# A change to a kernel

A Trainium2 kernel in raw Bass. Each change is traced through the code before it is run; then its result is given, and at the end why.

## The inputs

From the reference program:

~~~python
kernel_name = 'mk_adj_resnorm_d1_adj_r2_607cfe'
_drawn_inputs = setup_inputs
def setup_inputs(seed: int=0):
    np.random.seed(seed)
    _w = jnp.asarray
    def _rec_inputs():
        import jax
        import jax.numpy as jnp
        _gk = jax.random.key(seed)
        x = -0.0002928 + 1 * jax.random.normal(jax.random.fold_in(_gk, 1), (16, 512, 256), jnp.float32)
        _a = jax.random.bernoulli(jax.random.fold_in(_gk, 2), 0.0078125, (16, 512, 512))
        _a = jnp.logical_or(_a, jnp.eye(512, dtype=bool))
        adj = _a.astype(jnp.int32)
        return (x, adj)
    x, adj = _rec_inputs()
    def _L0_gnn_setup():
        import jax, jax.numpy as jnp
        import numpy as np
        B, N, D = (8, 512, 256)
        NH = 8
        DK = D // NH
        key = jax.random.key(seed)
        ks = jax.random.split(key, 6)
        x = jax.random.normal(ks[0], (B, N, D), dtype=jnp.float32)
        adj = jax.random.randint(ks[1], (B, N, N), 0, 2, dtype=jnp.int32)
        adj = jnp.maximum(adj, jnp.eye(N, dtype=jnp.int32)[None])
        s = 1.0 / np.sqrt(D)
        Wq = jax.random.normal(ks[2], (D, D), dtype=jnp.float32) * s
        Wk = jax.random.normal(ks[3], (D, D), dtype=jnp.float32) * s
        Wv = jax.random.normal(ks[4], (D, D), dtype=jnp.float32) * s
        Wo = jax.random.normal(ks[5], (D, D), dtype=jnp.float32) * s
        return {'x': x, 'adj': adj, 'Wq': Wq, 'Wk': Wk, 'Wv': Wv, 'Wo': Wo}
    _L0_gnn_all = _L0_gnn_setup()
    _L0_gnn_in = {k: v for k, v in _L0_gnn_all.items() if k in ('Wq', 'Wk', 'Wv', 'Wo')}
    del _L0_gnn_all
    return {'x': x, 'adj': adj, 'L0_gnn_Wq': _L0_gnn_in['Wq'], 'L0_gnn_Wk': _L0_gnn_in['Wk'], 'L0_gnn_Wv': _L0_gnn_in['Wv'], 'L0_gnn_Wo': _L0_gnn_in['Wo']}
def setup_inputs(seed=0):
    import zlib
    import numpy as np
    out = dict(_drawn_inputs(seed))
    spreads = {}
    factors = {}
    for name, (base, spread) in spreads.items():
        noise = np.random.default_rng([zlib.crc32(name.encode()), seed]).standard_normal(out[name].shape)
        drawn = base * np.exp(spread * noise) if base else spread * noise
        out[name] = jnp.asarray(drawn.astype(out[name].dtype))
    for name, factor in factors.items():
        out[name] = (out[name] * factor).astype(out[name].dtype)
    return out
~~~

## The kernel

This version passes the check below.

~~~python
from contextlib import ExitStack
import concourse.bass as bass
from concourse import mybir
F32 = mybir.dt.float32
F32R = mybir.dt.float32r
BF16 = mybir.dt.bfloat16
I32 = mybir.dt.int32
ALU = mybir.AluOpType
ACT = mybir.ActivationFunctionType
B, N, D, H = 16, 512, 256, 8
DK = D // H
P = 128
NT = N // P
KT = D // P
HG = P // DK
G = H // HG
TILES = H * NT
ROWS = 3 * DK
SCALE = 1.0 / float(DK) ** 0.5
MASKED = -1.0e30
EPS = 1e-5
PACKS = 6 * HG * 16
FIRST, LAST = -3, B
LOOP_FROM, LOOP_TO = 2, B - 4
class Batch:
    def __init__(self, off, j=None, low=0):
        self.off, self.j, self.low = off, j, low
    def plus(self, n):
        return Batch(self.off + n, self.j, self.low)
    @property
    def parity(self):
        return self.off % 2
    @property
    def exists(self):
        return self.j is not None or 0 <= self.off < B
    def count(self, per_batch, k):
        if self.j is None:
            return self.off * per_batch + k
        assert 2 * self.low * per_batch + self.off * per_batch + k > 0
        return self.j * (2 * per_batch) + (self.off * per_batch + k)
    def count_of_parity(self, per_batch, k):
        if self.j is None:
            return (self.off // 2) * per_batch + k
        assert (self.low + self.off // 2) * per_batch + k > 0
        return self.j * per_batch + ((self.off // 2) * per_batch + k)
    @property
    def index(self):
        return self.off if self.j is None else self.j * 2 + self.off
def wait(eng, sem, value):
    if not isinstance(value, int) or value > 0:
        eng.wait_ge(sem, value)
def wait_apart(eng, sem, value, passed):
    if not isinstance(value, int) or value > 0:
        eng.wait_ge(sem, value).then_inc(passed, 1)
def run_periods(eng, period):
    for b in range(FIRST, LOOP_FROM):
        period(Batch(b))
    with eng.Fori(LOOP_FROM // 2, LOOP_TO // 2) as j:
        for off in range(2):
            period(Batch(off, j, LOOP_FROM // 2))
    for b in range(LOOP_TO, LAST + 1):
        period(Batch(b))
SHORT = [
    (0, 1, "x_t", 0, 2), (0, 3, "x_t", 1, 2),
    (1, 1, "max_t", 1, 0), (1, 3, "qk", 0, 2),
    (2, 1, "qk", 1, 2),
    (3, 1, "qk", 2, 2), (3, 3, "qk", 3, 2),
    (4, 1, "out", 0, -1), (4, 3, "out", 1, -1),
    (5, 1, "max_t", 0, 1), (5, 3, "mask_t", 0, 1),
    (6, 1, "mask_t", 1, 1),
    (7, 1, "v", 0, 1), (7, 3, "v", 1, 1),
]
def graph_attention(nc, x, adj, wq, wk, wv, wo, out):
    with ExitStack() as ctx:
        def sb(name, shape, dt):
            return ctx.enter_context(nc.sbuf_tensor(name, shape, dt))
        def psum(name):
            return ctx.enter_context(nc.psum_tensor(name, [P, 512], F32))
        def sem(name):
            return ctx.enter_context(nc.semaphore(name))
        w_sb = {n: sb(f"w_{n}", [P, KT, D], F32) for n in "qkvo"}
        ident = sb("ident", [P, P], F32)
        ident_bf = sb("ident_bf", [P, P], BF16)
        ones = sb("ones", [P, DK], F32)
        minus_half = sb("minus_half", [P, NT], F32)
        x_in = sb("x_in", [P, NT, D], F32)
        adj_in = sb("adj_in", [P, NT // 2, N], I32)
        y = sb("y", [P, NT, D], F32)
        mask = [sb(f"mask{p}", [P, NT, N], BF16) for p in range(2)]
        mask_t = [sb(f"mask_t{p}", [P, NT, N], BF16) for p in range(2)]
        x_t = [sb(f"x_t{p}", [P, KT, N], F32) for p in range(2)]
        hi = [[sb(f"hi_{n}{g}", [P, N], F32R) for g in range(G)] for n in "qk"]
        lo = [[sb(f"lo_{n}{g}", [P, N], F32R) for g in range(G)] for n in "qk"]
        q_pack = [sb(f"q_pack{p}", [P, H, N], F32R) for p in range(2)]
        k_pack = [sb(f"k_pack{p}", [P, H, N], F32R) for p in range(2)]
        v_sb = [sb(f"v_sb{p}", [P, NT, D], F32) for p in range(2)]
        row_max = [sb(f"row_max{p}", [P, NT, H], F32) for p in range(2)]
        neg_max_hi = sb("neg_max_hi", [HG, N], F32R)
        neg_max_lo = sb("neg_max_lo", [HG, N], F32R)
        probs_t = sb("probs_t", [P, H - 1, NT, N], F32)
        probs_sum = sb("probs_sum", [P, HG, N], F32)
        inv_den = sb("inv_den", [P, N], F32)
        attn_t = [sb(f"attn_t{g}", [P, N], F32) for g in range(G)]
        stats = sb("stats", [P, NT, 6], F32)
        mean_var = sb("mean_var", [P, NT, 2], F32)
        var_eps = sb("var_eps", [P, NT], F32)
        rstd = sb("rstd", [P, NT], F32)
        ps_s = [psum(f"ps_s{i}") for i in range(2)]
        ps_st = [psum(f"ps_st{i}") for i in range(2)]
        ps_pv = psum("ps_pv")
        ps_den = psum("ps_den")
        ps_short = [psum(f"ps_short{i}") for i in range(2)]
        w_loaded = sem("w_loaded")
        x_loaded = sem("x_loaded")
        adj_loaded = sem("adj_loaded")
        residual_loaded = sem("residual_loaded")
        packs_laid = [[sem(f"packs_laid{p}{g}") for g in range(G)] for p in range(2)]
        max_laid = [[sem(f"max_laid{p}{g}") for g in range(G)] for p in range(2)]
        out_stored = sem("out_stored")
        x_t_ready = sem("x_t_ready")
        qk_ready = sem("qk_ready")
        max_t_ready = sem("max_t_ready")
        mask_t_ready = sem("mask_t_ready")
        v_ready = sem("v_ready")
        out_ready = sem("out_ready")
        scores_ready = sem("scores_ready")
        scores_t_ready = sem("scores_t_ready")
        den_ready = sem("den_ready")
        pv_ready = sem("pv_ready")
        x_t_copied = sem("x_t_copied")
        hi_copied = sem("hi_copied")
        max_hi_copied = sem("max_hi_copied")
        mask_t_copied = sem("mask_t_copied")
        v_copied = sem("v_copied")
        probs_ready = sem("probs_ready")
        consts_made = sem("consts_made")
        mask_made = sem("mask_made")
        lo_copied = sem("lo_copied")
        max_lo_copied = sem("max_lo_copied")
        max_done = sem("max_done")
        inv_den_made = sem("inv_den_made")
        attn_ready = sem("attn_ready")
        residual_added = sem("residual_added")
        stats_made = sem("stats_made")
        mean_var_made = sem("mean_var_made")
        var_eps_made = sem("var_eps_made")
        normed = sem("normed")
        dve_passed = sem("dve_passed")
        sp_passed = sem("sp_passed")
        zeroed = sem("zeroed")
        idents_made = sem("idents_made")
        partly_summed = sem("partly_summed")
        probs_summed = sem("probs_summed")
        rstd_made = sem("rstd_made")
        def buffer_of(h):
            return h if h < H - 1 else HG - 1
        x_v = x.rearrange("b (t p) d -> b p t d", p=P)
        adj_v = adj.rearrange("b (t p) m -> b p t m", p=P)
        out_v = out.rearrange("b (t p) d -> b p t d", p=P)
        SHORT_READ = {"x_t": (x_t_copied, 2), "qk": (lo_copied, 4), "max_t": (max_lo_copied, 2),
                      "mask_t": (mask_t_copied, 2), "v": (v_copied, 2), "out": (residual_added, 2)}
        def wait_short_bank(eng, b, i):
            while True:
                i -= 2
                if i < 0:
                    b, i = b.plus(-1), i + len(SHORT)
                if b.j is None and b.off < FIRST:
                    return
                _, _, job, part, rel = SHORT[i]
                if b.plus(rel).exists:
                    s, per = SHORT_READ[job]
                    wait(eng, s, b.plus(rel).count(per, part + 1))
                    return
        block = ctx.enter_context(nc.Block())
        @block.sync
        def _(sp):
            for n, w in zip("qkvo", (wq, wk, wv, wo)):
                sp.dma_start(w_sb[n][:, :, :], w.rearrange("(k p) n -> p k n", p=P)).then_inc(w_loaded, 16)
            def lay_out(b, prev, h):
                g, r = h // HG, (h % HG) * DK
                if h % HG == 0:
                    wait_apart(sp, lo_copied, b.count(4, 2 * g + 2), sp_passed)
                if prev.exists:
                    wait(sp, scores_t_ready, prev.count(TILES, NT * (h + 1)))
                for pack, srcs in ((q_pack, (hi[0], lo[0], hi[0])), (k_pack, (hi[1], hi[1], lo[1]))):
                    for c, src in enumerate(srcs):
                        sp.dma_start(pack[b.parity][c * DK:(c + 1) * DK, h, :].bitcast(F32),
                                     src[g][r:r + DK, :].bitcast(F32)).then_inc(packs_laid[b.parity][g], 16)
            def load_adj(b, half):
                wait_apart(sp, mask_made, b.count(2, half), sp_passed)
                sp.dma_start(adj_in[:, :, :], adj_v[b.index, :, 2 * half:2 * half + 2, :]).then_inc(adj_loaded, 16)
            def period(b):
                nx, pk, last = b.plus(3), b.plus(2), b.plus(-1)
                if nx.exists:
                    wait_apart(sp, x_t_ready, nx.count(2, 0), sp_passed)
                    sp.dma_start(x_in[:, :, :], x_v[nx.index]).then_inc(x_loaded, 16)
                if last.exists:
                    wait_apart(sp, out_stored, last.count(16, 0), sp_passed)
                    sp.dma_start(y[:, :, :], x_v[last.index]).then_inc(residual_loaded, 16)
                if pk.exists:
                    lay_out(pk, b, 0)
                    load_adj(pk, 1)
                    for h in range(1, HG):
                        lay_out(pk, b, h)
                if nx.exists:
                    load_adj(nx, 0)
                if pk.exists:
                    for h in range(HG, H - 1):
                        lay_out(pk, b, h)
                if last.exists:
                    wait_apart(sp, normed, last.count(1, 1), sp_passed)
                    sp.dma_start(out_v[last.index], y[:, :, :]).then_inc(out_stored, 16)
                if pk.exists:
                    lay_out(pk, b, H - 1)
            run_periods(sp, period)
            sp.wait_ge(out_stored, 16 * B)
        @block.tensor
        def _(pe):
            pe.wait_ge(idents_made, 2)
            pe.wait_ge(consts_made, 1)
            pe.wait_ge(w_loaded, 64)
            def scores(b, h, t):
                if h % HG == 0 and t == 0:
                    wait(pe, packs_laid[b.parity][h // HG], b.count_of_parity(PACKS, PACKS))
                wait(pe, max_done, b.count(TILES, NT * h + t - 1))
                pe.matmul(ps_s[t % 2][:, :], q_pack[b.parity][0:ROWS, h, t * P:(t + 1) * P],
                          k_pack[b.parity][0:ROWS, h, :], start=True, stop=True).then_inc(scores_ready, 1)
            def scores_transposed(b, h, t):
                if h % HG == 0 and t == 0:
                    wait(pe, max_laid[b.parity][h // HG], b.count_of_parity(32, 32))
                if h == 0 and t == 0:
                    wait(pe, mask_t_copied, b.count(2, 2))
                wait(pe, probs_ready, b.count(TILES, NT * h + t - 1))
                pe.matmul(ps_st[t % 2][:, :], k_pack[b.parity][0:ROWS + 2, h, t * P:(t + 1) * P],
                          q_pack[b.parity][0:ROWS + 2, h, :], start=True, stop=False)
                pe.matmul(ps_st[t % 2][:, :], ident_bf[:, :], mask_t[b.parity][:, t, :],
                          start=False, stop=True).then_inc(scores_t_ready, 1)
            def probs_times_v(b, g, t):
                if t == 0:
                    wait(pe, probs_ready, b.count(TILES, NT * HG * (g + 1)))
                    wait(pe, v_copied, b.count(2, 2))
                for i in range(HG):
                    h = g * HG + i
                    mm = pe.matmul(ps_pv[i * DK:(i + 1) * DK, :], v_sb[b.parity][:, t, h * DK:(h + 1) * DK],
                                   probs_t[:, buffer_of(h), t, :], start=(t == 0), stop=(t == NT - 1))
                if t == NT - 1:
                    mm.then_inc(pv_ready, 1)
            def denominators(b, g):
                wait(pe, probs_summed, b.count(H, HG * (g + 1)))
                wait(pe, attn_ready, b.count(2, g))
                for i in range(HG):
                    mm = pe.matmul(ps_den[i * DK:(i + 1) * DK, :], ones[:, :], probs_sum[:, i, :],
                                   start=True, stop=True)
                mm.then_inc(den_ready, 1)
            def x_transposed(b, k, bank):
                pe.wait_ge(x_loaded, b.count(16, 16))
                for t in range(NT):
                    mm = pe.transpose(bank[:, t * P:(t + 1) * P], x_in[:, t, k * P:(k + 1) * P], ident[:, :])
                mm.then_inc(x_t_ready, 1)
            def project_qk(b, u, bank):
                wait(pe, x_t_copied, b.count(2, 2))
                g = u // 2
                for k in range(KT):
                    mm = pe.matmul(bank[:, :], w_sb["qk"[u % 2]][:, k, g * P:(g + 1) * P], x_t[b.parity][:, k, :],
                                   start=(k == 0), stop=(k == KT - 1))
                mm.then_inc(qk_ready, 1)
            def project_v(b, u, bank):
                for t in (2 * u, 2 * u + 1):
                    for k in range(KT):
                        mm = pe.matmul(bank[:, (t % 2) * D:(t % 2 + 1) * D], x_t[b.parity][:, k, t * P:(t + 1) * P],
                                       w_sb["v"][:, k, :], start=(k == 0), stop=(k == KT - 1))
                mm.then_inc(v_ready, 1)
            def max_transposed(b, g, bank):
                wait(pe, max_done, b.count(TILES, NT * HG * (g + 1)))
                for t in range(NT):
                    mm = pe.transpose(bank[0:HG, t * P:(t + 1) * P], row_max[b.parity][:, t, g * HG:(g + 1) * HG],
                                      ident[:, :])
                mm.then_inc(max_t_ready, 1)
            def mask_transposed(b, u, bank):
                wait(pe, mask_made, b.count(2, 2))
                half = bank[:, :].bitcast(BF16)
                for mt in (2 * u, 2 * u + 1):
                    for t in range(NT):
                        at = (mt % 2) * N + t * P
                        mm = pe.transpose(half[:, at:at + P], mask[b.parity][:, t, mt * P:(mt + 1) * P], ident_bf[:, :])
                mm.then_inc(mask_t_ready, 1)
            def project_out(b, u, bank):
                wait(pe, attn_ready, b.count(2, 2))
                for t in (2 * u, 2 * u + 1):
                    for g in range(G):
                        mm = pe.matmul(bank[:, (t % 2) * D:(t % 2 + 1) * D], attn_t[g][:, t * P:(t + 1) * P],
                                       w_sb["o"][:, g, :], start=(g == 0), stop=(g == G - 1))
                mm.then_inc(out_ready, 1)
            jobs = {"x_t": x_transposed, "qk": project_qk, "v": project_v, "max_t": max_transposed,
                    "mask_t": mask_transposed, "out": project_out}
            def period(b):
                for h in range(H):
                    for t in range(NT):
                        if b.exists:
                            scores_transposed(b, h, t)
                        if b.plus(1).exists:
                            scores(b.plus(1), h, t)
                        for i, (slot, after, job, part, rel) in enumerate(SHORT):
                            if (slot, after) == (h, t) and b.plus(rel).exists:
                                wait_short_bank(pe, b, i)
                                jobs[job](b.plus(rel), part, ps_short[i % 2])
                        if t == 2:
                            for slot, pb, g in ((1, b.plus(-1), 1), (5, b, 0)):
                                if pb.exists and h == slot:
                                    denominators(pb, g)
                                    probs_times_v(pb, g, 0)
                                    probs_times_v(pb, g, 1)
                                if pb.exists and h == slot + 1:
                                    probs_times_v(pb, g, 2)
                                    probs_times_v(pb, g, 3)
            run_periods(pe, period)
        @block.scalar
        def _(act):
            def probs(b, h, t):
                if t == 0 and h in (0, HG - 1, H - 1):
                    wait(act, pv_ready, b.count(2, {0: -1, HG - 1: 0, H - 1: 1}[h]))
                act.wait_ge(scores_t_ready, b.count(TILES, NT * h + t + 1))
                act.activation(probs_t[:, buffer_of(h), t, :], ps_st[t % 2][:, :], ACT.Exp,
                               scale=SCALE).then_inc(probs_ready, 1)
            def copy_x_t(b, k, bank):
                wait(act, v_ready, b.count(2, -2))
                act.wait_ge(x_t_ready, b.count(2, k + 1))
                act.copy(x_t[b.parity][:, k, :], bank[:, :]).then_inc(x_t_copied, 1)
            def copy_hi(b, u, bank):
                g, prev = u // 2, b.plus(-1)
                wait(act, packs_laid[prev.parity][g], prev.count_of_parity(PACKS, PACKS))
                act.wait_ge(qk_ready, b.count(4, u + 1))
                act.copy(hi[u % 2][g][:, :], bank[:, :]).then_inc(hi_copied, 1)
            def copy_v(b, u, bank):
                wait(act, pv_ready, b.count(2, -2))
                act.wait_ge(v_ready, b.count(2, u + 1))
                act.copy(v_sb[b.parity][:, 2 * u:2 * u + 2, :],
                         bank[:, :].rearrange("p (t d) -> p t d", t=2)).then_inc(v_copied, 1)
            def copy_max_hi(b, g, bank):
                if g == 1:
                    act.wait_ge(max_laid[b.parity][0], b.count_of_parity(32, 32))
                elif b.plus(-1).exists:
                    act.wait_ge(max_laid[b.plus(-1).parity][1], b.plus(-1).count_of_parity(32, 32))
                act.wait_ge(max_t_ready, b.count(2, g + 1))
                act.mul(neg_max_hi[:, :], bank[0:HG, :], -1.0).then_inc(max_hi_copied, 1)
            def copy_mask_t(b, u, bank):
                wait(act, scores_t_ready, b.count(TILES, -TILES))
                act.wait_ge(mask_t_ready, b.count(2, u + 1))
                act.copy(mask_t[b.parity][:, 2 * u:2 * u + 2, :],
                         bank[:, :].bitcast(BF16).rearrange("p (t n) -> p t n", t=2)).then_inc(mask_t_copied, 1)
            def lay_out_max(b, g):
                act.wait_ge(max_lo_copied, b.count(2, g + 1))
                for r, src in enumerate((neg_max_hi, neg_max_lo)):
                    act.dma_start(q_pack[b.parity][ROWS + r:ROWS + r + 1, g * HG:(g + 1) * HG, :].bitcast(F32),
                                  src[:, :].bitcast(F32)).then_inc(max_laid[b.parity][g], 16)
            jobs = {"x_t": copy_x_t, "qk": copy_hi, "v": copy_v, "max_t": copy_max_hi, "mask_t": copy_mask_t}
            def period(b):
                for h in range(H):
                    for t in range(NT):
                        if b.exists:
                            probs(b, h, t)
                        if (h, t) == (1, 3) and b.exists:
                            lay_out_max(b, 1)
                        if (h, t) == (5, 3) and b.plus(1).exists:
                            lay_out_max(b.plus(1), 0)
                        for i, (slot, after, job, part, rel) in enumerate(SHORT):
                            if (slot, after) == (h, t) and b.plus(rel).exists and job in jobs:
                                jobs[job](b.plus(rel), part, ps_short[i % 2])
            run_periods(act, period)
        @block.vector
        def _(dve):
            for p in range(2):
                dve.memset(k_pack[p][ROWS:P, :, :].bitcast(F32), 1.0)
            dve.memset(minus_half[:, :], -0.5)
            dve.memset(ones[:, :], 1.0).then_inc(consts_made, 1)
            def maximum(b, h, t):
                if h == 0 and t == 0:
                    wait(dve, max_t_ready, b.count(2, -2))
                    dve.wait_ge(mask_made, b.count(2, 2))
                wait_apart(dve, scores_ready, b.count(TILES, NT * h + t + 1), dve_passed)
                dve.tensor_tensor_reduce(ps_s[t % 2][:, :], ps_s[t % 2][:, :], mask[b.parity][:, t, :], 1.0, -3.0e38,
                                         ALU.add, ALU.max, row_max[b.parity][:, t, h:h + 1]).then_inc(max_done, 1)
            def make_mask(b, half):
                if half == 0:
                    wait(dve, mask_t_ready, b.count(2, -2))
                dve.wait_ge(adj_loaded, b.count(32, 16 * half + 16))
                dve.tensor_scalar(mask[b.parity][:, 2 * half:2 * half + 2, :], adj_in[:, :, :], 0, MASKED,
                                  ALU.is_equal, ALU.mult).then_inc(mask_made, 1)
            def copy_lo(b, u, bank):
                dve.wait_ge(hi_copied, b.count(4, u + 1))
                dve.tensor_tensor(lo[u % 2][u // 2][:, :], bank[:, :], hi[u % 2][u // 2][:, :].bitcast(F32),
                                  ALU.subtract).then_inc(lo_copied, 1)
            def copy_max_lo(b, g, bank):
                dve.wait_ge(max_hi_copied, b.count(2, g + 1))
                dve.scalar_tensor_tensor(out=neg_max_lo[:, :], in0=bank[0:HG, :], scalar=-1.0,
                                         in1=neg_max_hi[:, :].bitcast(F32), op0=ALU.mult,
                                         op1=ALU.subtract).then_inc(max_lo_copied, 1)
            def normalise(b, g):
                dve.wait_ge(pv_ready, b.count(2, g + 1))
                dve.reciprocal(inv_den[:, :], ps_den[:, :]).then_inc(inv_den_made, 1)
                wait(dve, out_ready, b.count(2, 0))
                dve.wait_ge(inv_den_made, b.count(2, g + 1))
                dve.scalar_tensor_tensor(out=attn_t[g][:, :], in0=ps_pv[:, :], scalar=0.0, in1=inv_den[:, :],
                                         op0=ALU.max, op1=ALU.mult).then_inc(attn_ready, 1)
            def add_residual(b, u, bank):
                dve.wait_ge(residual_loaded, b.count(16, 16))
                dve.wait_ge(out_ready, b.count(2, u + 1))
                rows = y[:, 2 * u:2 * u + 2, :].rearrange("p t d -> p (t d)")
                dve.tensor_tensor(rows, bank[:, :], rows, ALU.add).then_inc(residual_added, 1)
            def statistics(b, t):
                dve.wait_ge(residual_added, b.count(2, t // 2 + 1))
                dve.bn_stats(stats[:, t, :], y[:, t, :]).then_inc(stats_made, 1)
            def mean_and_variance(b):
                wait_apart(dve, stats_made, b.count(NT, NT), dve_passed)
                for t in range(NT):
                    ins = dve.bn_aggr(mean_var[:, t, :], stats[:, t, :])
                ins.then_inc(mean_var_made, 1)
                dve.wait_ge(mean_var_made, b.count(1, 1))
                dve.tensor_scalar(var_eps[:, :], mean_var[:, :, 1], EPS, None, ALU.add).then_inc(var_eps_made, 1)
            def normalise_rows(b):
                dve.wait_ge(rstd_made, b.count(1, 1))
                for t in range(NT):
                    ins = dve.tensor_scalar(y[:, t, :], y[:, t, :], mean_var[:, t, 0:1],
                                            rstd[:, t:t + 1], ALU.subtract, ALU.mult)
                ins.then_inc(normed, 1)
            jobs = {"qk": copy_lo, "max_t": copy_max_lo, "out": add_residual}
            def period(b):
                last = b.plus(-1)
                for h in range(H):
                    for t in range(NT):
                        if b.plus(1).exists:
                            maximum(b.plus(1), h, t)
                        if h in (1, 3) and t == 2 and b.plus(2).exists:
                            make_mask(b.plus(2), h // 2)
                        if (h, t) == (3, 0) and last.exists:
                            normalise(last, 1)
                        if (h, t) == (7, 0) and b.exists:
                            normalise(b, 0)
                        if h == 5 and last.exists:
                            statistics(last, t)
                        if (h, t) == (6, 0) and last.exists:
                            mean_and_variance(last)
                        if (h, t) == (7, 2) and last.exists:
                            normalise_rows(last)
                        for i, (slot, after, job, part, rel) in enumerate(SHORT):
                            if (slot, after) == (h, t) and b.plus(rel).exists and job in jobs:
                                jobs[job](b.plus(rel), part, ps_short[i % 2])
            run_periods(dve, period)
        @block.gpsimd
        def _(pool):
            for n, idt in enumerate((ident, ident_bf)):
                pool.memset(idt[:, :], 0.0).then_inc(zeroed, 1)
                pool.wait_ge(zeroed, n + 1)
                pool.affine_select(out=idt[:, :], in_=idt[:, :], compare_op=ALU.not_equal, fill=1.0, base=0,
                                   pattern=[[-1, P]], channel_multiplier=1).then_inc(idents_made, 1)
            pool.wait_ge(consts_made, 1)
            def sum_probs(b, h):
                g, i = h // HG, h % HG
                if i == 0:
                    wait(pool, den_ready, b.count(2, g))
                pool.wait_ge(probs_ready, b.count(TILES, NT * (h + 1)))
                total, part = probs_sum[:, i, :], probs_t[:, buffer_of(h), :, :]
                pool.tensor_tensor(total, part[:, 0, :], part[:, 1, :], ALU.add).then_inc(partly_summed, 1)
                pool.wait_ge(partly_summed, b.count(2 * H, 2 * h + 1))
                pool.tensor_tensor(total, total, part[:, 2, :], ALU.add).then_inc(partly_summed, 1)
                pool.wait_ge(partly_summed, b.count(2 * H, 2 * h + 2))
                pool.tensor_tensor(total, total, part[:, 3, :], ALU.add).then_inc(probs_summed, 1)
            def period(b):
                last = b.plus(-1)
                for h in range(H):
                    if b.exists:
                        sum_probs(b, h)
                    if h == 5 and last.exists:
                        pool.wait_ge(var_eps_made, last.count(1, 1))
                        pool.tensor_tensor(rstd[:, :], var_eps[:, :], minus_half[:, :], ALU.pow).then_inc(rstd_made, 1)
            run_periods(pool, period)
def kernel(x, adj, L0_gnn_Wq, L0_gnn_Wk, L0_gnn_Wv, L0_gnn_Wo):
    import numpy as np
    import concourse.bacc as bacc
    from concourse.bass_utils import run_bass_kernel_spmd
    nc = bacc.Bacc("TRN2", target_bir_lowering=False, num_devices=1)
    arrays = {"in_x": x, "in_adj": adj, "in_wq": L0_gnn_Wq, "in_wk": L0_gnn_Wk, "in_wv": L0_gnn_Wv, "in_wo": L0_gnn_Wo}
    arrays = {name: np.ascontiguousarray(a) for name, a in arrays.items()}
    ins = [nc.dram_tensor(name, a.shape, mybir.dt.from_np(a.dtype), kind="ExternalInput").ap()
           for name, a in arrays.items()]
    out = nc.dram_tensor("out", (B, N, D), F32, kind="ExternalOutput").ap()
    graph_attention(nc, *ins, out)
    result = run_bass_kernel_spmd(nc, [arrays], core_ids=[0])
    return result.results[0]["out"]
~~~

## The check

Each version is built for the chip and then run in the instruction-level simulator with its race detector on. The run must end, and the outputs must be finite and agree with the reference within bounds. A version can fail by a data race, a semaphore race, a deadlock, NaN or inf, wrong values, a read of memory that it has not written, or a refusal by the build. The simulator fills memory that was never written with NaN and refuses most reads of bytes that still belong to an earlier tile.

## Change 1, to the kernel above

~~~diff
--- before.py
+++ after.py
@@ -19,7 +19,10 @@
 SCALE = 1.0 / float(DK) ** 0.5
 MASKED = -1.0e30
 EPS = 1e-5
-PACKS = 6 * HG * 16
+PACKS = 6 * 16
+SEEDED = (0, 1, 2, 3)
+AHEAD = 2
+ST_BANKS = 3
 FIRST, LAST = -3, B
 LOOP_FROM, LOOP_TO = 2, B - 4
 class Batch:
@@ -62,11 +65,11 @@
         period(Batch(b))
 SHORT = [
     (0, 1, "x_t", 0, 2), (0, 3, "x_t", 1, 2),
-    (1, 1, "max_t", 1, 0), (1, 3, "qk", 0, 2),
-    (2, 1, "qk", 1, 2),
+    (1, 1, "max_t", 1, 0), (1, 2, "den", 1, -1), (1, 3, "qk", 0, 2),
+    (2, 3, "qk", 1, 2),
     (3, 1, "qk", 2, 2), (3, 3, "qk", 3, 2),
     (4, 1, "out", 0, -1), (4, 3, "out", 1, -1),
-    (5, 1, "max_t", 0, 1), (5, 3, "mask_t", 0, 1),
+    (5, 1, "max_t", 0, 1), (5, 2, "den", 0, 0), (5, 3, "mask_t", 0, 1),
     (6, 1, "mask_t", 1, 1),
     (7, 1, "v", 0, 1), (7, 3, "v", 1, 1),
 ]
@@ -95,8 +98,7 @@
         k_pack = [sb(f"k_pack{p}", [P, H, N], F32R) for p in range(2)]
         v_sb = [sb(f"v_sb{p}", [P, NT, D], F32) for p in range(2)]
         row_max = [sb(f"row_max{p}", [P, NT, H], F32) for p in range(2)]
-        neg_max_hi = sb("neg_max_hi", [HG, N], F32R)
-        neg_max_lo = sb("neg_max_lo", [HG, N], F32R)
+        neg_max = sb("neg_max", [HG, N], F32R)
         probs_t = sb("probs_t", [P, H - 1, NT, N], F32)
         probs_sum = sb("probs_sum", [P, HG, N], F32)
         inv_den = sb("inv_den", [P, N], F32)
@@ -106,9 +108,8 @@
         var_eps = sb("var_eps", [P, NT], F32)
         rstd = sb("rstd", [P, NT], F32)
         ps_s = [psum(f"ps_s{i}") for i in range(2)]
-        ps_st = [psum(f"ps_st{i}") for i in range(2)]
+        ps_st = [psum(f"ps_st{i}") for i in range(ST_BANKS)]
         ps_pv = psum("ps_pv")
-        ps_den = psum("ps_den")
         ps_short = [psum(f"ps_short{i}") for i in range(2)]
         w_loaded = sem("w_loaded")
         x_loaded = sem("x_loaded")
@@ -117,6 +118,7 @@
         packs_laid = [[sem(f"packs_laid{p}{g}") for g in range(G)] for p in range(2)]
         max_laid = [[sem(f"max_laid{p}{g}") for g in range(G)] for p in range(2)]
         out_stored = sem("out_stored")
+        bits_set = sem("bits_set")
         x_t_ready = sem("x_t_ready")
         qk_ready = sem("qk_ready")
         max_t_ready = sem("max_t_ready")
@@ -127,16 +129,16 @@
         scores_t_ready = sem("scores_t_ready")
         den_ready = sem("den_ready")
         pv_ready = sem("pv_ready")
+        mask_seeded = sem("mask_seeded")
         x_t_copied = sem("x_t_copied")
         hi_copied = sem("hi_copied")
-        max_hi_copied = sem("max_hi_copied")
+        max_copied = sem("max_copied")
         mask_t_copied = sem("mask_t_copied")
         v_copied = sem("v_copied")
         probs_ready = sem("probs_ready")
         consts_made = sem("consts_made")
         mask_made = sem("mask_made")
         lo_copied = sem("lo_copied")
-        max_lo_copied = sem("max_lo_copied")
         max_done = sem("max_done")
         inv_den_made = sem("inv_den_made")
         attn_ready = sem("attn_ready")
@@ -154,11 +156,14 @@
         rstd_made = sem("rstd_made")
         def buffer_of(h):
             return h if h < H - 1 else HG - 1
+        def bank_before(n):
+            return n - ST_BANKS if n >= ST_BANKS else (TILES - 1 - (TILES - 1 - n) % ST_BANKS) - TILES
         x_v = x.rearrange("b (t p) d -> b p t d", p=P)
         adj_v = adj.rearrange("b (t p) m -> b p t m", p=P)
         out_v = out.rearrange("b (t p) d -> b p t d", p=P)
-        SHORT_READ = {"x_t": (x_t_copied, 2), "qk": (lo_copied, 4), "max_t": (max_lo_copied, 2),
-                      "mask_t": (mask_t_copied, 2), "v": (v_copied, 2), "out": (residual_added, 2)}
+        SHORT_READ = {"x_t": (x_t_copied, 2), "qk": (lo_copied, 4), "max_t": (max_copied, 2),
+                      "mask_t": (mask_t_copied, 2), "v": (v_copied, 2), "out": (residual_added, 2),
+                      "den": (inv_den_made, 2 * NT)}
         def wait_short_bank(eng, b, i):
             while True:
                 i -= 2
@@ -169,23 +174,22 @@
                 _, _, job, part, rel = SHORT[i]
                 if b.plus(rel).exists:
                     s, per = SHORT_READ[job]
-                    wait(eng, s, b.plus(rel).count(per, part + 1))
+                    each = NT if job == "den" else 1
+                    wait(eng, s, b.plus(rel).count(per, each * (part + 1)))
                     return
         block = ctx.enter_context(nc.Block())
         @block.sync
         def _(sp):
             for n, w in zip("qkvo", (wq, wk, wv, wo)):
                 sp.dma_start(w_sb[n][:, :, :], w.rearrange("(k p) n -> p k n", p=P)).then_inc(w_loaded, 16)
-            def lay_out(b, prev, h):
-                g, r = h // HG, (h % HG) * DK
-                if h % HG == 0:
-                    wait_apart(sp, lo_copied, b.count(4, 2 * g + 2), sp_passed)
+            def lay_out(b, prev, g):
+                wait_apart(sp, lo_copied, b.count(4, 2 * g + 2), sp_passed)
                 if prev.exists:
-                    wait(sp, scores_t_ready, prev.count(TILES, NT * (h + 1)))
+                    wait(sp, scores_t_ready, prev.count(TILES, NT * HG * (g + 1)))
                 for pack, srcs in ((q_pack, (hi[0], lo[0], hi[0])), (k_pack, (hi[1], hi[1], lo[1]))):
                     for c, src in enumerate(srcs):
-                        sp.dma_start(pack[b.parity][c * DK:(c + 1) * DK, h, :].bitcast(F32),
-                                     src[g][r:r + DK, :].bitcast(F32)).then_inc(packs_laid[b.parity][g], 16)
+                        sp.dma_start(pack[b.parity][c * DK:(c + 1) * DK, g * HG:(g + 1) * HG, :].bitcast(F32),
+                                     src[g][:, :].bitcast(F32)).then_inc(packs_laid[b.parity][g], 16)
             def load_adj(b, half):
                 wait_apart(sp, mask_made, b.count(2, half), sp_passed)
                 sp.dma_start(adj_in[:, :, :], adj_v[b.index, :, 2 * half:2 * half + 2, :]).then_inc(adj_loaded, 16)
@@ -198,20 +202,15 @@
                     wait_apart(sp, out_stored, last.count(16, 0), sp_passed)
                     sp.dma_start(y[:, :, :], x_v[last.index]).then_inc(residual_loaded, 16)
                 if pk.exists:
+                    load_adj(pk, 1)
                     lay_out(pk, b, 0)
-                    load_adj(pk, 1)
-                    for h in range(1, HG):
-                        lay_out(pk, b, h)
                 if nx.exists:
                     load_adj(nx, 0)
-                if pk.exists:
-                    for h in range(HG, H - 1):
-                        lay_out(pk, b, h)
                 if last.exists:
                     wait_apart(sp, normed, last.count(1, 1), sp_passed)
                     sp.dma_start(out_v[last.index], y[:, :, :]).then_inc(out_stored, 16)
                 if pk.exists:
-                    lay_out(pk, b, H - 1)
+                    lay_out(pk, b, 1)
             run_periods(sp, period)
             sp.wait_ge(out_stored, 16 * B)
         @block.tensor
@@ -219,6 +218,11 @@
             pe.wait_ge(idents_made, 2)
             pe.wait_ge(consts_made, 1)
             pe.wait_ge(w_loaded, 64)
+            for bank in ps_st:
+                for t in range(NT):
+                    mm = pe.matmul(bank[:, t * P:(t + 1) * P], ident_bf[:, :], ident_bf[:, :], start=(t == 0),
+                                   stop=(t == NT - 1), skip_group_check=True)
+            mm.then_inc(bits_set, 1)
             def scores(b, h, t):
                 if h % HG == 0 and t == 0:
                     wait(pe, packs_laid[b.parity][h // HG], b.count_of_parity(PACKS, PACKS))
@@ -227,29 +231,35 @@
                           k_pack[b.parity][0:ROWS, h, :], start=True, stop=True).then_inc(scores_ready, 1)
             def scores_transposed(b, h, t):
                 if h % HG == 0 and t == 0:
-                    wait(pe, max_laid[b.parity][h // HG], b.count_of_parity(32, 32))
-                if h == 0 and t == 0:
-                    wait(pe, mask_t_copied, b.count(2, 2))
-                wait(pe, probs_ready, b.count(TILES, NT * h + t - 1))
-                pe.matmul(ps_st[t % 2][:, :], k_pack[b.parity][0:ROWS + 2, h, t * P:(t + 1) * P],
-                          q_pack[b.parity][0:ROWS + 2, h, :], start=True, stop=False)
-                pe.matmul(ps_st[t % 2][:, :], ident_bf[:, :], mask_t[b.parity][:, t, :],
-                          start=False, stop=True).then_inc(scores_t_ready, 1)
+                    wait(pe, max_laid[b.parity][h // HG], b.count_of_parity(16, 16))
+                bank, seeded = ps_st[(NT * h + t) % ST_BANKS], t in SEEDED
+                if seeded:
+                    pe.wait_ge(mask_seeded, b.count(len(SEEDED) * H, len(SEEDED) * h + SEEDED.index(t) + 1))
+                else:
+                    if h == 0:
+                        pe.wait_ge(mask_t_copied, b.count(2, 2))
+                    wait(pe, probs_ready, b.count(TILES, bank_before(NT * h + t) + 1))
+                mm = pe.matmul(bank[:, :], k_pack[b.parity][0:ROWS + 1, h, t * P:(t + 1) * P],
+                               q_pack[b.parity][0:ROWS + 1, h, :], start=not seeded, stop=seeded, skip_group_check=True)
+                if not seeded:
+                    mm = pe.matmul(bank[:, :], ident_bf[:, :], mask_t[b.parity][:, t, :], start=False, stop=True,
+                                   skip_group_check=True)
+                mm.then_inc(scores_t_ready, 1)
             def probs_times_v(b, g, t):
                 if t == 0:
                     wait(pe, probs_ready, b.count(TILES, NT * HG * (g + 1)))
                     wait(pe, v_copied, b.count(2, 2))
+                    wait(pe, attn_ready, b.count(2, g))
                 for i in range(HG):
                     h = g * HG + i
                     mm = pe.matmul(ps_pv[i * DK:(i + 1) * DK, :], v_sb[b.parity][:, t, h * DK:(h + 1) * DK],
                                    probs_t[:, buffer_of(h), t, :], start=(t == 0), stop=(t == NT - 1))
                 if t == NT - 1:
                     mm.then_inc(pv_ready, 1)
-            def denominators(b, g):
+            def denominators(b, g, bank):
                 wait(pe, probs_summed, b.count(H, HG * (g + 1)))
-                wait(pe, attn_ready, b.count(2, g))
                 for i in range(HG):
-                    mm = pe.matmul(ps_den[i * DK:(i + 1) * DK, :], ones[:, :], probs_sum[:, i, :],
+                    mm = pe.matmul(bank[i * DK:(i + 1) * DK, :], ones[:, :], probs_sum[:, i, :],
                                    start=True, stop=True)
                 mm.then_inc(den_ready, 1)
             def x_transposed(b, k, bank):
@@ -292,7 +302,7 @@
                                        w_sb["o"][:, g, :], start=(g == 0), stop=(g == G - 1))
                 mm.then_inc(out_ready, 1)
             jobs = {"x_t": x_transposed, "qk": project_qk, "v": project_v, "max_t": max_transposed,
-                    "mask_t": mask_transposed, "out": project_out}
+                    "mask_t": mask_transposed, "out": project_out, "den": denominators}
             def period(b):
                 for h in range(H):
                     for t in range(NT):
@@ -307,7 +317,6 @@
                         if t == 2:
                             for slot, pb, g in ((1, b.plus(-1), 1), (5, b, 0)):
                                 if pb.exists and h == slot:
-                                    denominators(pb, g)
                                     probs_times_v(pb, g, 0)
                                     probs_times_v(pb, g, 1)
                                 if pb.exists and h == slot + 1:
@@ -320,8 +329,15 @@
                 if t == 0 and h in (0, HG - 1, H - 1):
                     wait(act, pv_ready, b.count(2, {0: -1, HG - 1: 0, H - 1: 1}[h]))
                 act.wait_ge(scores_t_ready, b.count(TILES, NT * h + t + 1))
-                act.activation(probs_t[:, buffer_of(h), t, :], ps_st[t % 2][:, :], ACT.Exp,
+                act.activation(probs_t[:, buffer_of(h), t, :], ps_st[(NT * h + t) % ST_BANKS][:, :], ACT.Exp,
                                scale=SCALE).then_inc(probs_ready, 1)
+            def seed(b, n):
+                if n % NT in SEEDED:
+                    if n == 0:
+                        act.wait_ge(bits_set, 1)
+                        act.wait_ge(mask_t_copied, b.count(2, 2))
+                    wait(act, probs_ready, b.count(TILES, bank_before(n) + 1))
+                    act.copy(ps_st[n % ST_BANKS][:, :], mask_t[b.parity][:, n % NT, :]).then_inc(mask_seeded, 1)
             def copy_x_t(b, k, bank):
                 wait(act, v_ready, b.count(2, -2))
                 act.wait_ge(x_t_ready, b.count(2, k + 1))
@@ -336,29 +352,31 @@
                 act.wait_ge(v_ready, b.count(2, u + 1))
                 act.copy(v_sb[b.parity][:, 2 * u:2 * u + 2, :],
                          bank[:, :].rearrange("p (t d) -> p t d", t=2)).then_inc(v_copied, 1)
-            def copy_max_hi(b, g, bank):
+            def copy_max(b, g, bank):
                 if g == 1:
-                    act.wait_ge(max_laid[b.parity][0], b.count_of_parity(32, 32))
+                    act.wait_ge(max_laid[b.parity][0], b.count_of_parity(16, 16))
                 elif b.plus(-1).exists:
-                    act.wait_ge(max_laid[b.plus(-1).parity][1], b.plus(-1).count_of_parity(32, 32))
+                    act.wait_ge(max_laid[b.plus(-1).parity][1], b.plus(-1).count_of_parity(16, 16))
                 act.wait_ge(max_t_ready, b.count(2, g + 1))
-                act.mul(neg_max_hi[:, :], bank[0:HG, :], -1.0).then_inc(max_hi_copied, 1)
+                act.mul(neg_max[:, :], bank[0:HG, :], -1.0).then_inc(max_copied, 1)
             def copy_mask_t(b, u, bank):
                 wait(act, scores_t_ready, b.count(TILES, -TILES))
                 act.wait_ge(mask_t_ready, b.count(2, u + 1))
                 act.copy(mask_t[b.parity][:, 2 * u:2 * u + 2, :],
                          bank[:, :].bitcast(BF16).rearrange("p (t n) -> p t n", t=2)).then_inc(mask_t_copied, 1)
             def lay_out_max(b, g):
-                act.wait_ge(max_lo_copied, b.count(2, g + 1))
-                for r, src in enumerate((neg_max_hi, neg_max_lo)):
-                    act.dma_start(q_pack[b.parity][ROWS + r:ROWS + r + 1, g * HG:(g + 1) * HG, :].bitcast(F32),
-                                  src[:, :].bitcast(F32)).then_inc(max_laid[b.parity][g], 16)
-            jobs = {"x_t": copy_x_t, "qk": copy_hi, "v": copy_v, "max_t": copy_max_hi, "mask_t": copy_mask_t}
+                act.wait_ge(max_copied, b.count(2, g + 1))
+                act.dma_start(q_pack[b.parity][ROWS:ROWS + 1, g * HG:(g + 1) * HG, :].bitcast(F32),
+                              neg_max[:, :].bitcast(F32)).then_inc(max_laid[b.parity][g], 16)
+            jobs = {"x_t": copy_x_t, "qk": copy_hi, "v": copy_v, "max_t": copy_max, "mask_t": copy_mask_t}
             def period(b):
                 for h in range(H):
                     for t in range(NT):
                         if b.exists:
+                            n = NT * h + t
                             probs(b, h, t)
+                            if n + AHEAD < TILES:
+                                seed(b, n + AHEAD)
                         if (h, t) == (1, 3) and b.exists:
                             lay_out_max(b, 1)
                         if (h, t) == (5, 3) and b.plus(1).exists:
@@ -366,6 +384,8 @@
                         for i, (slot, after, job, part, rel) in enumerate(SHORT):
                             if (slot, after) == (h, t) and b.plus(rel).exists and job in jobs:
                                 jobs[job](b.plus(rel), part, ps_short[i % 2])
+                        if b.plus(1).exists and NT * h + t >= TILES - AHEAD:
+                            seed(b.plus(1), NT * h + t + AHEAD - TILES)
             run_periods(act, period)
         @block.vector
         def _(dve):
@@ -390,18 +410,18 @@
                 dve.wait_ge(hi_copied, b.count(4, u + 1))
                 dve.tensor_tensor(lo[u % 2][u // 2][:, :], bank[:, :], hi[u % 2][u // 2][:, :].bitcast(F32),
                                   ALU.subtract).then_inc(lo_copied, 1)
-            def copy_max_lo(b, g, bank):
-                dve.wait_ge(max_hi_copied, b.count(2, g + 1))
-                dve.scalar_tensor_tensor(out=neg_max_lo[:, :], in0=bank[0:HG, :], scalar=-1.0,
-                                         in1=neg_max_hi[:, :].bitcast(F32), op0=ALU.mult,
-                                         op1=ALU.subtract).then_inc(max_lo_copied, 1)
             def normalise(b, g):
                 dve.wait_ge(pv_ready, b.count(2, g + 1))
-                dve.reciprocal(inv_den[:, :], ps_den[:, :]).then_inc(inv_den_made, 1)
                 wait(dve, out_ready, b.count(2, 0))
-                dve.wait_ge(inv_den_made, b.count(2, g + 1))
+                dve.wait_ge(inv_den_made, b.count(2 * NT, NT * (g + 1)))
                 dve.scalar_tensor_tensor(out=attn_t[g][:, :], in0=ps_pv[:, :], scalar=0.0, in1=inv_den[:, :],
                                          op0=ALU.max, op1=ALU.mult).then_inc(attn_ready, 1)
+            def invert(b, g, piece, bank):
+                if piece == 0:
+                    dve.wait_ge(den_ready, b.count(2, g + 1))
+                    wait(dve, attn_ready, b.count(2, g))
+                at = slice(piece * P, (piece + 1) * P)
+                dve.reciprocal(inv_den[:, at], bank[:, at]).then_inc(inv_den_made, 1)
             def add_residual(b, u, bank):
                 dve.wait_ge(residual_loaded, b.count(16, 16))
                 dve.wait_ge(out_ready, b.count(2, u + 1))
@@ -423,7 +443,7 @@
                     ins = dve.tensor_scalar(y[:, t, :], y[:, t, :], mean_var[:, t, 0:1],
                                             rstd[:, t:t + 1], ALU.subtract, ALU.mult)
                 ins.then_inc(normed, 1)
-            jobs = {"qk": copy_lo, "max_t": copy_max_lo, "out": add_residual}
+            jobs = {"qk": copy_lo, "out": add_residual}
             def period(b):
                 last = b.plus(-1)
                 for h in range(H):
@@ -432,10 +452,12 @@
                             maximum(b.plus(1), h, t)
                         if h in (1, 3) and t == 2 and b.plus(2).exists:
                             make_mask(b.plus(2), h // 2)
-                        if (h, t) == (3, 0) and last.exists:
-                            normalise(last, 1)
-                        if (h, t) == (7, 0) and b.exists:
-                            normalise(b, 0)
+                        for slot, pb, g in ((1, last, 1), (5, b, 0)):
+                            if pb.exists and (h, t) in ((slot, 3), (slot + 1, 0), (slot + 1, 1), (slot + 1, 2)):
+                                i = SHORT.index((slot, 2, "den", g, -g))
+                                invert(pb, g, (t + 1) % NT, ps_short[i % 2])
+                            if pb.exists and (h, t) == (slot + 2, 0):
+                                normalise(pb, g)
                         if h == 5 and last.exists:
                             statistics(last, t)
                         if (h, t) == (6, 0) and last.exists:
@@ -480,6 +502,8 @@
     from concourse.bass_utils import run_bass_kernel_spmd
     nc = bacc.Bacc("TRN2", target_bir_lowering=False, num_devices=1)
     arrays = {"in_x": x, "in_adj": adj, "in_wq": L0_gnn_Wq, "in_wk": L0_gnn_Wk, "in_wv": L0_gnn_Wv, "in_wo": L0_gnn_Wo}
+    for name in ("in_wq", "in_wk"):
+        arrays[name] = np.asarray(arrays[name]).reshape(D, G, HG, DK).transpose(0, 1, 3, 2).reshape(D, D)
     arrays = {name: np.ascontiguousarray(a) for name, a in arrays.items()}
     ins = [nc.dram_tensor(name, a.shape, mybir.dt.from_np(a.dtype), kind="ExternalInput").ap()
            for name, a in arrays.items()]
~~~

### Trace

**Step 1. The hunks in order.**
- Constants: `PACKS` falls to 96; `SEEDED`, `AHEAD = 2` and `ST_BANKS = 3` are new.
- `SHORT`: two "den" jobs are added at (1,2) and (5,2); qk 1 moves from (2,1) to (2,3); there are 16 entries.
- Buffers: `neg_max` replaces two tensors; `ps_st` gets three banks; `ps_den` goes.
- Semaphores: `bits_set`, `mask_seeded`, `max_copied` are added; the max_hi/max_lo pair goes.
- `bank_before`, `SHORT_READ["den"]`, and the `each` factor in `wait_short_bank`.
- Sync: `lay_out` runs per group of heads; `load_adj(pk, 1)` comes first.
- Tensor: matmuls that set bits; `scores_transposed` adds onto a seed; `denominators` writes a short bank.
- Scalar: `seed`, `copy_max`, a one-row `lay_out_max`.
- Vector: `copy_max_lo` goes; `invert` in four pieces; `normalise` no longer inverts.
- Host: columns of wq and wk are permuted.

**Step 2. Space and PACKS.** PSUM holds 2 + 3 + 1 + 2 = 8 banks, as before. SBUF shrinks. Each `lay_out(b, prev, g)` issues 2 × 3 DMAs of 16, which is 96 = `PACKS` on `packs_laid[parity][g]`. The counts agree.

**Step 3. Does the permuted layout land the right rows?** The host's `reshape(D, G, HG, DK).transpose(0, 1, 3, 2)` makes column g*128 + d*4 + r, so partition d*4 + r of `hi[..][g]` holds dimension d of head r. The destination `pack[...][c*DK:(c+1)*DK, g*HG:(g+1)*HG, :]` walks (d, r, n), and the source walks (d*4 + r, n). Both have 65536 elements in one order, and the destination takes its partitions from dim 0. q and k agree, and wv is untouched.

**Step 4. Are the written bits right for a seed?** At the start each `ps_st` bank gets four matmuls of 128 columns, with `start=(t == 0)`. The first clears the bank's bits and sets columns 0 to 127; the others overwrite and set theirs. All t are in `SEEDED`, so `start=not seeded` is always False and nothing clears those bits afterwards. The Trainium skill's PSUM page says that ScalarE writes change no bits and that a matmul without `first_mm` adds where the bit is set. The copy of 0 or -1e30 is therefore added to. The write is fp32, which is legal for ScalarE.

**Step 5. Bank reuse for seeds.** `bank_before(0)` = 31 - 1 - 32 = -2, `bank_before(1)` = -1, `bank_before(2)` = -3: tiles 30, 31 and 29 of the previous batch, whose residues mod 3 are 0, 1 and 2. For n = 5 it is 2, with wait `probs_ready` 3. `seed(b, n)` follows `probs(b, n-2)` on the scalar queue, so its wait is met by work issued earlier there. `mask_seeded` goes to 32b + n + 1, which is what the tensor engine awaits. For batch 0, seeds 0 and 1 are issued in period -1 after `mask_t` was copied at (5,3) and (6,1). The order closes through `mask_seeded` and `scores_t_ready`.

**Step 6. One row for the maximum.** `q_pack` row 96 times ones in `k_pack` row 96 subtracts the rounded maximum. The rounding is the same for every key of a query, so it cancels between numerator and denominator. One DMA per group gives 16, and the waits use 16.

**Step 7. Which bank does each short job use?** Numbered: 0 x_t0, 1 x_t1, 2 max_t1, 3 den1, 4 qk0, 5 qk1, 6 qk2, 7 qk3, 8 out0, 9 out1, 10 max_t0, 11 den0, 12 mask_t0, 13 mask_t1, 14 v0, 15 v1. The length is even, so parity holds over periods. den1 and den0 both lie in `ps_short[1]`. Their successors in that bank are qk1 (entry 5, at (2,3)) and mask_t1 (entry 13, at (6,1)).

**Step 8. den1 to qk1.** The vector engine inverts at (1,3), (2,0), (2,1), (2,2), pieces 0 to 3. Before qk1, `wait_short_bank` asks for `inv_den_made` of batch b-1 at `count(8, 8)`, all four pieces of g = 1. The tensor engine asks at (2,3), after it has issued `scores(b+1, 2, 2)` and (2,3). The vector queue can get through (2,2), so the wait can be met.

**Step 9. den0 to mask_t1.** Is the same true at (6,1)? Pieces come at `(slot, 3), (slot + 1, 0), (slot + 1, 1), (slot + 1, 2)` with slot 5: piece 0 at (5,3), 1 at (6,0), 2 at (6,1), 3 at (6,2). Entry 13 steps back to 11, job den, part 0, rel 0, and waits `inv_den_made` at `b.count(8, 4*1)` = 8b + 4, so piece 3 is included.

Period 0, with b = 0: batches 0 and 1 exist, so entry 13 runs for batch 1 and its wait is `inv_den_made` ≥ 4. At (6,1) the tensor queue holds `scores_transposed(0, 6, 1)`, `scores(1, 6, 1)`, then this wait, then the mask transposes. `scores(1, 6, 2)` comes in the next trip, behind the wait. `scores_ready` can reach 32 + 24 + 1 + 1 = 58 before the wait.

On the vector queue at (6,1): `maximum(1, 6, 1)` needs 58, is met, and piece 2 follows; `inv_den_made` = 3. At (6,2) the first call is `maximum(b.plus(1), h, t)`, with `wait_apart(dve, scores_ready, b.count(TILES, NT * h + t + 1), dve_passed)`: 32 + 24 + 2 + 1 = 59. `invert` for piece 3 is written after it in the same trip.

So the tensor engine waits for 4 and has 3; the vector engine waits for 59 and has 58. Each increment stands behind the other's wait in its own queue. Does anything else raise `inv_den_made`? Only `invert` does, and batch -1 does not exist, so den1 added nothing. Could the tensor engine pass its wait? The skill gives it a pull-ahead of LDWEIGHTS only, with matmuls in program order. The cycle holds on every schedule.

**Step 10. Is anything met earlier?** Before period 0's slot 6, den0 at (5,2) takes bank 1 after entry 7 (out1 of batch -1 is absent), waiting on `lo_copied` of batch 2, which is met. Piece 0 waits on `den_ready` ≥ 1, which comes from the tensor engine's (5,2) after `probs_summed` ≥ 4, and the pool reaches that from `probs_ready` 16. `load_adj(pk, 1)` waits only for half 0's mask. `probs_times_v` has `attn_ready` at 0 for the first group, so no wait. No race or unwritten read appears on this path.

**Step 11. Weighing.** The seed onto set bits is the boldest access and closes by the initial matmuls. The certain fault is the cycle at (6,1)/(6,2) of period 0: qk1 sits one trip after the last piece of its denominator, but mask_t1 sits one trip before. The forecast is a deadlock between the tensor and vector engines.

Verdict before the run: it deadlocks (chance of passing: 3 in 100).

### Result

The version deadlocked.

~~~text
DeadlockException: Deadlock detected!
simulate(): machine quiescent with 16 timeline(s) still parked — deadlock:
  core 0 I-114: parked on SemWait { wait: SyncWait { sync_type: semaphore, id: 121, ant_name: Some("scores_t_ready"), wait_mode: sem_ge_imm, wait_value: Some(32), wait_reg: None }, receive_overhead_ns: 0 }
  core 0 I-2906: parked on SemWait { wait: SyncWait { sync_type: semaphore, id: 117, ant_name: Some("mask_t_ready"), wait_mode: sem_ge_imm, wait_value: Some(4), wait_reg: None }, receive_overhead_ns: 8 }
  core 0 I-4442: parked on SemWait { wait: SyncWait { sync_type: semaphore, id: 120, ant_name: Some("scores_ready"), wait_mode: sem_ge_imm, wait_value: Some(59), wait_reg: None }, receive_overhead_ns: 11 }
  core 0 I-5520: parked on SemWait { wait: SyncWait { sync_type: semaphore, id: 130, ant_name: Some("probs_ready"), wait_mode: sem_ge_imm, wait_value: Some(28), wait_reg: None }, receive_overhead_ns: 35 }
[cut]
~~~

## Trying a fix

Step 9 found this cycle. The vector engine's `scores_ready` 59 is its `maximum(1, 6, 2)`. The scalar engine's `mask_t_ready` 4 is `copy_mask_t` behind the blocked job; `scores_t_ready` 32 (sync) and `probs_ready` 28 (pool) follow. The tensor engine's line is likely cut. mask_t1 must follow piece 3.

~~~diff
--- before.py
+++ after.py
@@ -71,5 +71,5 @@
     (4, 1, "out", 0, -1), (4, 3, "out", 1, -1),
     (5, 1, "max_t", 0, 1), (5, 2, "den", 0, 0), (5, 3, "mask_t", 0, 1),
-    (6, 1, "mask_t", 1, 1),
+    (6, 3, "mask_t", 1, 1),
     (7, 1, "v", 0, 1), (7, 3, "v", 1, 1),
 ]
~~~

At (6,3) the tensor engine has already issued the scores for (6,2), so the vector engine can finish piece 3 and meet the wait. The list order and bank parity stay. The scalar engine copies mask_t1 at (6,3), before the next batch's first seed at (7,2), and v1 reuses the bank at (7,3). qk1 already stands at (2,3). The remaining risk is a race or numerical fault in the seeds or the denominators that the deadlock hid. Chance of passing: 85 in 100.

The patched version passed the check.

The run confirms the patch, which was not run on a chip: it cures the fault by issuing mask_t1 after piece 3, as qk1 at (2,3) already does for the other denominator. It gives up two trips of room before the first seed at (7,2) and v1 at (7,3). That the tensor engine's line was among those left out was a guess. The untouched hunks passed together; none was tested alone.

## Why change 1 failed

A wait on the tensor queue holds back every later matmul, so the read that it waits for may not stand, on the vector queue, behind a wait for one of those matmuls. The rule follows from program order in the two queues. Before change 1, `ps_den` was a bank of its own and no short job waited on it. A chip would likely hang too (not run): by the Trainium skill's TensorE page VectorE is strict FIFO and matmuls keep program order.

The trace in hindsight. The forecast of a deadlock was right, by the real cause. Step 9 decided it. Step 8 holds as well: qk1 at (2,3) comes after the last piece at (2,2), so only the group 0 denominator closes a cycle. The patched version, which keeps every other line of change 1, settles the doubts over the seed onto set bits, the single maximum row and the permuted columns for this check. Its pass says nothing of the chip for the seeds.

To carry over. When a PSUM buffer moves into a bank shared in rotation, place the last read of it, on its own engine's queue, against the trip where the next user waits for that read. The read must not stand behind work that the waiting engine issues only after that wait.
